# A change to a kernel

A Trainium2 kernel in Tile. Each change is traced through the code before it is run; then its result is given, and at the end why.

## The inputs

The reference program's inputs, by name, type and shape:

~~~text
L0_attn_hidden_states: float32 [8, 512, 256]
L0_attn_attention_mask: float32 [4, 256]
L0_attn_rel_embeddings: float32 [128, 256]
L0_attn_Wq: float32 [256, 256]
L0_attn_bq: float32 [256]
L0_attn_Wk: float32 [256, 256]
L0_attn_bk: float32 [256]
L0_attn_Wv: float32 [256, 256]
L0_attn_bv: float32 [256]
L0_attn_Wo: float32 [256, 256]
L0_attn_bo: float32 [256]
L0_attn_ln_scale: float32 [256]
L0_attn_ln_bias: float32 [256]
L0_ffn_W1: float32 [1024, 256]
L0_ffn_b1: float32 [1024]
L0_ffn_W2: float32 [256, 1024]
L0_ffn_b2: float32 [256]
L0_ffn_scale: float32 []
L1_attn_Wqkv: float32 [768, 256]
L1_attn_bqkv: float32 [768]
L1_attn_Wproj: float32 [256, 256]
L1_attn_bproj: float32 [256]
L1_ffn_router_weight: float32 [32, 256]
L1_ffn_router_bias: float32 [32]
L1_ffn_gate_w: float32 [32, 128, 256]
L1_ffn_up_w: float32 [32, 128, 256]
L1_ffn_down_w: float32 [32, 256, 128]
L1_ffn_shared_gate_w: float32 [256, 256]
L1_ffn_shared_up_w: float32 [256, 256]
L1_ffn_shared_down_w: float32 [256, 256]
~~~

## The kernel

This version passes the check below. Parts that the changes do not touch are left out, as marked.

~~~python
from collections import deque
from contextlib import ExitStack
from functools import partial
import numpy as np
import concourse.bass as bass
import concourse.tile as tile
from concourse import mybir
from concourse._compat import with_exitstack
from concourse.masks import make_identity
F32 = mybir.dt.float32
I32 = mybir.dt.int32
U32 = mybir.dt.uint32
AF = mybir.ActivationFunctionType
ALU = mybir.AluOpType
AX = mybir.AxisListType
PSUM = bass.MemoryType.PSUM
DRAM = bass.MemoryType.DRAM
P = 128
B, S, H = 8, 512, 256
NT = S // P
NK = H // P
NH, HD = 16, 16
NG = 4
# ... lines 24 to 29 stand in the diff
FF = 1024
NF = FF // P
NE = 32
TOPK = 4
ROUTE_SCALE = 2.5
LOW = -3.0e38
NTOK = B * S
NB = B * NT
NS = NTOK * TOPK // P + NE
TILES = 8
ROW = 264
def _batch_norm_stats(nc, pool, tiles, eps, mhalf):
    n = len(tiles)
    mv = pool.tile([P, n, 2], F32, tag=f"mv{n}", name="mv")
    for i, t in enumerate(tiles):
        st = pool.tile([P, 6], F32, tag="bnst", name="st", bufs=4)
        nc.vector.bn_stats(st, t)
        nc.vector.bn_aggr(mv[:, i, :], st)
    var = pool.tile([P, n], F32, tag=f"var{n}", name="var")
    nc.vector.tensor_scalar(var, mv[:, :, 1], eps, None, ALU.add)
    rstd = pool.tile([P, n], F32, tag=f"rstd{n}", name="rstd")
    nc.gpsimd.tensor_tensor(rstd, var, mhalf[:, :n], ALU.pow)
    return mv, rstd
def _normalize(nc, out, x, mv, rstd, i):
    nc.vector.tensor_scalar(out, x, mv[:, i, 0:1], rstd[:, i : i + 1], ALU.subtract, ALU.mult)
class _Evacuate:
    def __init__(self, nc, pattern="av"):
        self.nc, self.pattern, self.n = nc, pattern, 0
    def __call__(self, out, in_):
        on = self.pattern[self.n % len(self.pattern)]
        self.n += 1
        if on == "a":
            self.nc.scalar.copy(out, in_)
        else:
            self.nc.vector.tensor_copy(out, in_)
def _transpose_rows(nc, psum, evac, outT, tiles, ident):
    n = len(tiles)
    for k in range(NK):
        pt = psum.tile([P, S], F32, tag="misc", name="pt")
        for i, t in enumerate(tiles):
            nc.tensor.transpose(pt[:, i * P : (i + 1) * P], t[:, k * P : (k + 1) * P], ident)
        evac(outT[:, k, :], pt[:, : n * P])
def _l0_attention(nc, tc, a, x, ident, mhalf, carry, prefetch):
    with ExitStack() as ctx:
        pool = lambda name, bufs, **kw: ctx.enter_context(tc.tile_pool(name=name, bufs=bufs, **kw))
        wp = pool("a_w", 1)
        dram = pool("a_dram", 1, space=DRAM)
        ps_a = pool("a_psa", 2, space=PSUM)
        ps_s = pool("a_pss", 2, space=PSUM)
        ps_t = pool("a_pst", 2, space=PSUM)
        ps_c = pool("a_psc", 1, space=PSUM)
        ps_m = pool("a_psm", 1, space=PSUM)
        evac = _Evacuate(nc)
        wqk = carry.tile([P, 2, NK, NH, 32], F32, tag="w1", name="wqk")
        wq, wk = wqk[:, 0], wqk[:, 1]
        wv = wp.tile([P, NK, H], F32, tag="wv", name="wv")
        wo = carry.tile([P, NC, H], F32, tag="wo", name="wo")
        posw = carry.tile([P, 2, NG, W], F32, tag="w2", name="pos")
        posc, posp = posw[:, 0], posw[:, 1]
        bias = wp.tile([P, 4, NG], F32, tag="bias", name="bias")
        xns = [carry.tile([P, NT, H], F32, tag=f"xn{n}", name=f"xn{n}") for n in range(3)]
        xnT = carry.tile([P, NK, S], F32, tag="xnT0", name="xnT")
        def load(b):
            nc.sync.dma_start(x[b], a["x"][b].rearrange("(t p) c -> p t c", p=P))
        def misc(name):
            if now < 0:
                return ps_t.tile([P, S], F32, tag="pst", name=name)
            return ps_m.tile([P, S], F32, tag="misc", name=name)
        def busy(n, w):
            idle = misc("idle")
            for _ in range(n):
                nc.tensor.matmul(idle, w[:, :P], w[:, :S], start=True, stop=True)
        def turn(b, k):
            pt = misc("pt")
            for t in range(NT):
                nc.tensor.transpose(pt[:, t * P : (t + 1) * P], xns[b % 3][:, t, k * P : (k + 1) * P], ident)
            evac(xnT[:, k, :], pt)
        now = -1
        shift = [dram.tile([4 * P, 2 * W], F32, tag=f"shift{n}", name=f"shift{n}") for n in range(NSHIFT)]
        sm, rows = {}, {}
        vs = [wp.tile([P, NT, 2, NH // 2, 2 * HD], F32, tag=f"v{n}", name=f"v{n}") for n in range(2)]
        winc, cleared = [None] * (2 * NT), list(vs)
        for p in range(2):
            for i, width in ((0, S + 2 * P), (1, S + 3 * P)):
                w = wp.tile([P, 2, width], F32, tag=f"winc{i}{p}", name="winc")
                cleared.append(w)
                winc[2 * i + p], winc[2 * (NT - 1 - i) + p] = w[:, :, :S], w[:, :, width - S :]
        def values(b, t):
            pv = misc("pv")
            for k in range(NK):
                nc.tensor.matmul(
                    pv[:, :H], xnT[:, k, t * P : (t + 1) * P], wv[:, k, :], start=k == 0, stop=k == NK - 1
                )
            by_head = lambda w: w.rearrange("p (h d) -> p h d", d=HD)
            for o in range(2):
                s = slice(o * H // 2, (o + 1) * H // 2)
                nc.vector.tensor_tensor(
                    vs[b % 2][:, t, o, :, HD * o : HD * o + HD], by_head(pv[:, s]), by_head(rows["bv"][:, s]), ALU.add
                )
# ... lines 129 to 144 stand in the diff
                for m in (n, n + 1):
                    nc.scalar.activation(sm[b, g][m], pqs[n], AF.Identity, bias=bias[:, m, g : g + 1], scale=scale)
            return [partial(half, wq, 0, -SCALE), partial(half, wk, 2, 1.0)]
        first = projection(0, 0)
        with tc.tile_pool(name="a_pos", bufs=1) as pp:
            b_rows = {n: pp.tile([P, NH, 32], F32, tag=n, name=n) for n in ("bq", "bk")}
            relT = pp.tile([P, NK, P], F32, tag="relT", name="relT")
            oh = pp.tile([P, 2, W], F32, tag="oh", name="oh")
            tail = pp.tile([P, 2], F32, tag="tail", name="tail")
            nc.sync.dma_start(wk.rearrange("p k h e -> p k (h e)"), a["wk_pad"].rearrange("(k p) m -> p k m", p=P))
            nc.sync.dma_start(relT, a["relT"].rearrange("(k p) m -> p k m", p=P))
            nc.scalar.dma_start(b_rows["bk"].rearrange("p h e -> p (h e)"), a["bk_pad"].partition_broadcast(P))
            nc.sync.dma_start(wq.rearrange("p k h e -> p k (h e)"), a["wq_pad"].rearrange("(k p) m -> p k m", p=P))
            nc.scalar.dma_start(b_rows["bq"].rearrange("p h e -> p (h e)"), a["bq_pad"].partition_broadcast(P))
            nc.sync.dma_start(oh, a["onehot"].rearrange("t p w -> p t w"))
            nc.scalar.dma_start(tail, a["tail"])
            nc.sync.dma_start(wv, a["wv"].rearrange("(k p) m -> p k m", p=P))
            for name in ("bv", "bo", "ln_scale", "ln_bias"):
                rows[name] = (wp if name == "bv" else carry).tile([P, H], F32, tag=name, name=name)
            nc.sync.dma_start(rows["bv"], a["bv"].partition_broadcast(P))
            aside = wp.tile([P, 2, P], F32, tag="aside", name="aside")
            nc.sync.dma_start(aside[:, 0, :], a["later"])
            nc.sync.dma_start(aside[:, 1, :], a["earlier"])
            zeros = pp.tile([P, 8 * W], F32, tag="zeros", name="zeros")
            nc.gpsimd.memset(zeros, 0.0)
            for d in shift:
                nc.sync.dma_start(d.rearrange("(p q) w -> p (q w)", p=P), zeros)
# ... lines 172 to 176 left out
            def normalized(pool, b):
                stats = []
                def measure(t):
                    stats.append(_batch_norm_stats(nc, pool, [x[b][:, i, :] for i in (t, t + 1)], 1e-5, mhalf))
# ... lines 181 to 183 left out
                return [partial(f, t) for f in (measure, norm) for t in (0, 2)]
            ready = normalized(pp, 0)
            measure, norm = ready[:2], ready[2:]
            def position_keys(lhsT, out):
                ps = misc("pk_ps")
# ... lines 189 to 196 left out
            def products():
                for (w, name), e0 in (((wq, "bq"), HD), ((wk, "bk"), HD + 2)):
                    for n, f in enumerate(ends):
                        e = e0 + n
                        for part in (w[:, 0], w[:, 1], b_rows[name]):
                            prod = pp.tile([P, NH, HD], F32, tag="prod", name="prod", bufs=4)
                            nc.gpsimd.tensor_tensor(prod, part[:, :, :HD], f, ALU.mult)
                            nc.vector.tensor_reduce(
                                part[:, :, e : e + 1].rearrange("p h e -> p (h e)"), prod, AX.X, ALU.add
                            )
                            yield
            pb = ps_m.tile([P, S], F32, tag="misc", name="pb")
            def bias_columns(n, name, e):
# ... lines 210 to 212 left out
                for g in range(NG):
                    c = NG * n + g
                    nc.tensor.matmul(
                        pb[:, c : c + 1],
                        row[:, 4 * g : 4 * g + 4, :].rearrange("p h e -> p (h e)"),
                        ident[:, 0:1],
# ... lines 219 to 221 left out
            with tc.manual_schedule():
# ... lines 223 to 227 left out
                for n, c in enumerate((P - 1, 0)):
                    f = pp.tile([P, NH, HD], F32, tag=f"end{n}", name=f"end{n}")
                    position_keys(lambda k: relT[:, k, c : c + 1].to_broadcast([P, P]), f)
                    ends.append(f)
                position_keys(lambda k: relT[:, k, :], pk[:, :, :HD])
                some = products()
                next(some)
                norm[0]()
                next(some)
                measure[1]()
                next(some)
                norm[1]()
                for g in range(NG):
                    for t, dst in ((0, posc), (1, posp)):
                        pe = ps_a.tile([P, S], F32, tag="psa", name="pe")
                        nc.tensor.matmul(
                            pe[:, :W], pk[:, 4 * g : 4 * g + 4, :].rearrange("p h e -> p (h e)"), oh[:, t, :], start=True, stop=True
                        )
                        nc.scalar.mul(dst[:, g, :], pe[:, :W], (1.0, -SCALE)[t])
                for t, dst in ((0, posc), (1, posp)):
                    nc.vector.tensor_copy(
                        dst[:, :, W - 1], tail[:, t : t + 1].to_broadcast([P, NG])
                    )
                for _ in range(3):
                    next(some)
                turn(0, 0)
                turn(0, 1)
                values(0, 0)
                values(0, 1)
                bias_columns(0, "bq", HD + 2)
                bias_columns(1, "bq", HD + 3)
                for _ in some:
# ... lines 260 to 269 stand in the diff
                for w in cleared[3:]:
                    nc.vector.memset(w, 0.0)
        sb = pool("a_sb", 2)
        ctx_ps = ps_c.tile([P, S], F32, tag="ctx", name="ctx_ps")
        def near(i):
            lo, hi = max(0, i - 1), min(NT, i + 2)
            return lo, hi, (lo - i + 1) * P, (hi - i + 1) * P
        steps = [(b, g, i, p) for b in range(B) for g in range(NG) for i in range(NT) for p in range(2)]
        wins, totals = {}, {}
        reads, adds = [], []
# ... lines 280 to 289 stand in the diff
            b, g, i, p = steps[u]
            s = sm[b, g]
            pas = [ps_a.tile([P, S], F32, tag="psa", name="pa") for j in range(2)]
            for t, (src, pos) in enumerate(((s[0], posc), (s[2], posp))):
                for pa, rs in zip(pas, heads(p)):
                    nc.tensor.matmul(
                        pa[:, t * W : (t + 1) * W], src[rs, i * P : (i + 1) * P], pos[rs, g, :], start=True, stop=True
                    )
                if t == 0 and between is not None:
                    between()
            st = sb.tile([P, 4, W], F32, tag="strip", name="strip", bufs=3)
            for j in range(2):
                nc.scalar.copy(st[:, 2 * j : 2 * j + 2, :].rearrange("p t w -> p (t w)"), pas[j])
            own = sb.tile([P, 2, 2, P], F32, tag="own", name="own", bufs=3)
            nc.gpsimd.tensor_tensor(
                own,
                aside.unsqueeze(2).to_broadcast([P, 2, 2, P]),
                st[:, :, W - 1 : W].rearrange("p (j t) o -> p t j o", t=2).to_broadcast([P, 2, 2, P]),
                ALU.mult,
            )
            d = shift[u % NSHIFT]
            nc.sync.dma_start(
                bass.AP(d.tensor, d.offset + P + 1, [[2 * W, P], [2 * W * P, 4], [1, W - 1]]), st[:, :, : W - 1]
            )
            wc = winc[u % (2 * NT)]
            wk_ = sb.tile([P, 2, WIN], F32, tag="winp", name="winp", bufs=8)
            def read():
                lo, hi, c0, c1 = near(i)
                for t, dst in ((1, wk_[:, :, c0:c1]), (0, wc[:, :, lo * P : hi * P])):
                    nc.sync.dma_start(
                        dst,
                        bass.AP(
                            d.tensor,
                            d.offset + t * 2 * W * P + P + c0,
                            [[2 * W - 1, P], [4 * W * P, 2], [1, c1 - c0]],
                        ),
                    )
            def add():
                for t, dst in ((1, wk_[:, :, P : 2 * P]), (0, wc[:, :, i * P : (i + 1) * P])):
                    nc.gpsimd.tensor_tensor(dst, dst, own[:, t], ALU.add)
            reads.append(read)
            adds.append(add)
            if len(reads) > 1:
                reads.pop(0)()
            if len(adds) > 2:
                adds.pop(0)()
            wins[u] = wc, wk_
        def products(n):
# ... lines 338 to 365 stand in the diff
            low = sb.tile([P, 1], F32, tag="low", name="low", bufs=6)
            nc.vector.tensor_tensor_reduce(e, sc, wins[n][0][:, j, :], 1.0, -LOW, ALU.add, ALU.min, low)
            r = 2 * p + j
            r = 2 * r + g % 2
            nc.scalar.activation(e, e, AF.Exp, bias=low, scale=-1.0, accum_out=totals[b, g // 2][:, i, r : r + 1])
            return e
        def turned(es):
            banks = [ps_t.tile([P, S], F32, tag="pst", name="et_ps") for _ in range(2)]
            for j, e in enumerate(es):
                for m in range(NT):
                    for f, bank in enumerate(banks):
                        rs, c = slice(64 * f, 64 * f + 64), (j * NT + m) * 64
                        nc.tensor.transpose(bank[:, c : c + 64], e[rs, m * P : (m + 1) * P], ident[rs, rs])
            et = sb.tile([P, 2, 2, NT, 64], F32, tag="et", name="et", bufs=4)
            for f, bank in enumerate(banks):
                nc.vector.tensor_copy(et[:, f].rearrange("p j m q -> p (j m q)"), bank)
            return [et[:, :, j] for j in range(2)]
        def weigh(n, ets, part):
            b, g, i, _ = steps[n]
            odd = g % 2 == 1
            for m in range(2 * part, 2 * part + 2):
                for r, et in enumerate(ets):
                    nc.tensor.matmul(
                        ctx_ps[32 * r : 32 * r + 32, i * P : (i + 1) * P],
                        vs[b % 2][:, m, g % 2, g // 2 * 4 + r, :],
                        et[:, :, m, :],
                        start=m == 0 and i == 0 and not odd,
                        stop=m == NT - 1 and odd,
                        skip_group_check=True,
                    )
            if part == 0 or i < NT - 1 or not odd:
# ... lines 397 to 400 left out
            nc.vector.reciprocal(rec, totals.pop((b, g // 2)))
# ... lines 402 to 405 left out
            quotients[b].append(partial(divide, b, c, wide))
        def divide(b, c, wide):
            spread = ps_m.tile([P, S], F32, tag="misc", name="spread")
            for i in range(NT):
                nc.tensor.transpose(spread[:, i * P : (i + 1) * P], wide[:, i, :], ident)
            nc.vector.tensor_tensor(c, c, spread, ALU.mult)
            cns[b].append(c)
        def finish(b):
            xn = xns[b % 3]
            stats = []
            def out(t, bank, pool):
                po = bank("po")
                for g in range(NC):
                    nc.tensor.matmul(
                        po[:, :H], cns[b][g][:, t * P : (t + 1) * P], wo[:, g, :], start=g == 0, stop=g == NC - 1
                    )
                nc.vector.tensor_tensor(xn[:, t, :], xn[:, t, :], po[:, :H], ALU.add)
                nc.gpsimd.tensor_tensor(xn[:, t, :], xn[:, t, :], rows["bo"], ALU.add)
            def measure(t, bank, pool):
                stats.append(_batch_norm_stats(nc, pool, [xn[:, i, :] for i in (t, t + 1)], 1e-7, mhalf))
            def norm(first, bank, pool):
                for t in (first, first + 1):
                    _normalize(nc, xn[:, t, :], xn[:, t, :], *stats[first // 2], t - first)
                    nc.gpsimd.tensor_tensor(xn[:, t, :], xn[:, t, :], rows["ln_scale"], ALU.mult)
                    nc.gpsimd.tensor_tensor(xn[:, t, :], xn[:, t, :], rows["ln_bias"], ALU.add)
                    nc.gpsimd.tensor_tensor(x[b][:, t, :], x[b][:, t, :], xn[:, t, :], ALU.add)
            return [*[partial(out, t) for t in range(NT)], *[partial(f, t) for f in (measure, norm) for t in (0, 2)]]
        plan, quotients = {}, {b: deque() for b in range(B)}
        def slot(steps, fs):
            for n, f in zip(steps, fs):
                plan.setdefault(n, []).append(f)
# ... lines 437 to 456 stand in the diff
                    load(3 + u)
                if u < AHEAD - 1:
                    busy(1, posc[:, 0:2].rearrange("p g w -> p (g w)"))
            es, ets = None, deque()
            for now in range(len(steps) + 3):
                n = now
                if n < len(steps):
                    b, g, i, p = steps[n]
# ... lines 465 to 471 stand in the diff
                        strips(n + AHEAD, more)
                    else:
                        if more is not None:
                            more()
# ... lines 476 to 485 stand in the diff
                    es = new
                if n % 2 and len(ets) >= 4:
                    four = [ets.popleft() for _ in range(4)]
                    weigh(n - 3, four, 0)
                elif n % 2 == 0 and n >= 4:
                    weigh(n - 4, four, 1)
                for f in plan.pop(n, ()):
                    f()
                for f in prefetch.get(n - len(steps), ()):
                    f(misc, sb)
            for n in sorted(plan):
                for f in plan[n]:
                    f()
    return rest
class _FFN:
    def __init__(self, nc, tc, a, x, ident, mhalf, carry, dram, rows):
        self.nc, self.tc, self.a, self.x, self.ident, self.mhalf = nc, tc, a, x, ident, mhalf
        self.carry, self.rows = carry, rows
        self.evac = _Evacuate(nc)
        self.b1 = carry.tile([P, NF], F32, tag="b1", name="b1")
        self.b2 = carry.tile([P, H], F32, tag="b2", name="b2")
        self.scale = carry.tile([P, 1], F32, tag="scale", name="scale")
        self.token_rows = [dram.tile([16, H], F32, tag=f"token_rows{n}", name=f"token_rows{n}") for n in range(2)]
        self.xn, self.xnT, self.stats, self.w = {}, {}, {}, {}
    def constants(self, *_):
        nc, a = self.nc, self.a
# ... lines 512 to 522 left out
    def prefetch(self):
        return {
            -200: [self.constants],
            -12: [self.load],
            -8: [partial(self.measure, 0)],
            -6: [partial(self.norm, 0)],
            -5: [partial(self.turn, 0, 0)],
            -4: [partial(self.turn, 0, 1)],
# ... lines 531 to 533 left out
    def measure(self, b, bank, pool):
# ... lines 535 to 537 left out
    def norm(self, b, bank, pool):
# ... lines 539 to 549 left out
    def spread_first(self, *_):
        self.first = self.even_rows(0, 0, self.carry, "xn2")
    def spread(self, b, pool):
        even = [self.even_rows(b, 0, pool, "even0") if b else self.first, self.even_rows(b, 1, pool, "even1")]
# ... lines 554 to 556 left out
    def turn(self, b, k, bank, pool):
        nc = self.nc
        if k == 0:
            self.xnT[b] = (pool if b else self.carry).tile([P, NK, S], F32, tag="xnT" if b else "xnT0", name="xnT")
        xnT = self.xnT[b]
        pt = bank("pt")
        for t in range(NT):
            nc.tensor.transpose(pt[:, t * P : (t + 1) * P], self.xn[b][:, t, k * P : (k + 1) * P], self.ident)
        self.evac(xnT[:, k, :], pt)
        if k == NK - 1:
            self.odd = self.carry.tile([P, NK, 8], F32, tag="odd", name="odd", bufs=2)
            nc.vector.tensor_scalar(self.odd, xnT[:, :, 2:17:2], self.scale, None, ALU.mult)
    def fold(self, b, n):
        nc = self.nc
        even, w1, w2 = self.w[b]
        for i in range(4):
            if n < 2:
                cols = slice(i * H, (i + 1) * H)
# ... lines 575 to 587 left out
    def run(self, rest, after):
        nc, tc, x, rows = self.nc, self.tc, self.x, self.rows
        with ExitStack() as ctx:
# ... lines 591 to 593 left out
            ps_h = pool("f_psh", 3, space=PSUM)
            ps_o = pool("f_pso", 2, space=PSUM)
            ps_m = pool("f_psm", 3, space=PSUM)
            filled = []
            def bank(name):
                return ps_m.tile([P, S], F32, tag="misc", name=name)
            empty = wp.tile([P, ROW], F32, tag="empty", name="empty")
            spare = wp.tile([P, NS], I32, tag="spare", name="spare")
            def hidden(b, f):
                ph = ps_h.tile([P, S], F32, tag="psh", name="ph")
                for k in range(NK):
                    nc.tensor.matmul(
                        ph, self.w[b][1][:, k, f * P : (f + 1) * P], self.xnT[b][:, k, :], start=k == 0, stop=k == NK - 1
# ... lines 607 to 615 left out
            def fill(n):
                part = slice(n * NS // B, (n + 1) * NS // B)
                to = rows.rearrange("(s p) c -> p s c", p=P)[:, part]
                filled.append(nc.sync.dma_start(to, empty.unsqueeze(1).to_broadcast([P, NS // B, ROW])))
            def number():
                with nc.allow_non_contiguous_dma(reason="a column of rows"):
                    filled.append(
# ... lines 623 to 626 left out
            with tc.manual_schedule():
# ... lines 628 to 632 left out
                for b in range(B):
                    hT = sb.tile([P, NF, S], F32, tag="hT", name="hT")
                    for f in range(NF):
                        hidden(b, f)
                        if rest:
                            rest.pop(0)(bank, sb)
# ... lines 639 to 651 left out
                        if f == 0:
                            self.measure(b + 1, bank, sb)
                        elif f == 2:
                            self.norm(b + 1, bank, sb)
# ... lines 656 to 659 left out
                        elif f in (4, 5):
                            self.turn(b + 1, f - 4, bank, sb)
# ... lines 662 to 671 left out
class _L1Inputs:
# ... lines 673 to 694 left out
    def norm(self, u):
        rstd, shift = self.stats.pop(u)
        xl = self.xl[u] = self.wp.tile([P, NT, H], F32, tag="xl", name="xl")
        for t, rows in enumerate(_halves(self.x, u)):
# ... lines 699 to 701 left out
class _Recorded:
    def __init__(self, engine):
        self.engine, self.last = engine, None
    def __getattr__(self, name):
        def call(*args, **kw):
            self.last = getattr(self.engine, name)(*args, **kw)
            return self.last
        return call
def _l1(nc, tc, a, x, out, ident, mhalf, rows, results, filled, inputs, early):
    U = B
    seen = lambda u: 4 if u % 4 < 2 else 8
    with ExitStack() as ctx:
# ... lines 714 to 716 left out
        sb = routing.enter_context(tc.tile_pool(name="m_sb", bufs=2, side="right"))
        ap = attention.enter_context(tc.tile_pool(name="b_sb", bufs=1))
        ps_a = routing.enter_context(tc.tile_pool(name="m_psa", bufs=2, space=PSUM))
        ps_d = routing.enter_context(tc.tile_pool(name="m_psd", bufs=3, space=PSUM))
        ps_u = routing.enter_context(tc.tile_pool(name="m_psu", bufs=1, space=PSUM))
        ps_o = routing.enter_context(tc.tile_pool(name="m_pso", bufs=1, space=PSUM))
# ... lines 723 to 726 left out
        for half in range(2):
            s = slice(half * P, (half + 1) * P)
# ... lines 729 to 734 left out
            shared.append((gate, up, down))
# ... lines 736 to 744 left out
        rb, before, earlier, pages = (consts[n] for n in ("router_bias", "before", "earlier", "pages"))
# ... lines 746 to 759 left out
        def after(ins, others):
            info = mybir.DependencyInfo(mybir.DependencyClass.Sync, mybir.DependencyReason.DATA)
            for o in others:
                tc.add_manual_dep(ins.ins, o.ins.name, info, reason="rows of DRAM")
        def scatter(group, to, index, source, last):
            ins = nc.gpsimd.indirect_dma_start(
                to, bass.IndirectOffsetOnAxis(ap=index, axis=0), source, None, bounds_check=last
            )
            tc.declare_no_dep(ins.ins, group=group, reason="rows are distinct")
            tc.add_to_no_dep_group(group, ins.ins)
            if group == "results":
                tc.declare_no_dep(ins.ins, group="gathers", reason="rows gathered are finished")
            if group == "rows":
                after(ins, filled)
            scattered[group].append(ins)
            return ins
        waiting = deque()
        def pace(free=False):
            for _ in range(min(2, len(waiting))):
                ins = waiting.popleft()()
                if not free:
                    after(ins, [vec.last])
        def busy(n, behind=()):
            idle = quick("idle")
            for _ in range(n):
                ins = nc.tensor.matmul(idle, inputs.wqkv[:, 0, :P], inputs.wqkv[:, 1, :S], start=True, stop=True)
                if behind:
                    after(ins, behind)
# ... lines 788 to 793 left out
        prods, sums, sc, softs, values, turned = {}, {}, {}, {}, {}, {}
# ... lines 795 to 802 left out
        def turn1(u, c):
# ... lines 804 to 806 left out
            for t in range(NT):
                nc.tensor.transpose(pt[:, t * P : (t + 1) * P], inputs.xl[u][:, t, c * P : (c + 1) * P], ident)
            nc.scalar.copy(xlT[u][:, c, :], pt)
        def project(u, c):
            to, tag, bufs = ((q, "q", 3), (k, "k", 6))[c // NK]
            if c % NK == 0:
                to[u] = ap.tile([P, NK, S], F32, tag=tag, name=tag, bufs=bufs)
            pq = quick("pq")
            for i in range(NK):
                nc.tensor.matmul(
                    pq, inputs.wqkv[:, i, c * P : (c + 1) * P], xlT[u][:, i, :], start=i == 0, stop=i == NK - 1
                )
            nc.scalar.activation(to[u][:, c % NK, :], pq, AF.Identity, bias=inputs.bcol[:, c : c + 1])
# ... lines 820 to 843 left out
        def summed(u, g):
            ps = quick("ps")
            for c in range(NK):
                for j in range(4):
                    nc.tensor.matmul(
# ... lines 849 to 853 left out
                        skip_group_check=True,
# ... lines 855 to 857 left out
        def scored(u, g):
            if g == 0:
                sc[u] = ap.tile([P, 8, NT * NH], F32, tag="sc", name="sc")
            pt = quick("pts")
            for t in range(NT):
                nc.tensor.transpose(pt[:, t * P : (t + 1) * P], sums[u, g][:, t * P : (t + 1) * P], ident)
            nc.scalar.copy(
                sc[u][:, 4 * g : 4 * g + 4, :].rearrange("p j (t h) -> p t j h", h=NH),
                pt.rearrange("p (t j e) -> p t j e", t=NT, e=32)[:, :, :, :NH],
            )
        def softmax1(u):
            s = sc[u][:, : seen(u), :]
# ... lines 870 to 873 left out
        def softmax2(u):
            s = sc[u][:, : seen(u), :]
# ... lines 876 to 879 left out
        def weighted(u, m):
            n, r = of_row(u, m)
            values[u, m] = w = ap.tile([P, NT, H], F32, tag="value", name="value", bufs=3)
            vec.tensor_tensor(
# ... lines 884 to 886 left out
                sc[u][:, m, :].rearrange("p (r c) -> p r c", r=2).unsqueeze(3).to_broadcast([P, 2, 2 * NH, HD]),
                ALU.mult,
            )
        def gathered(u, m):
            if m == 0:
                turned[u] = [ps_o.tile([P, S], F32, tag=f"pso{c}", name=f"ao{c}") for c in range(NK)]
            w, last = values.pop((u, m)), m == seen(u) - 1
            for c, ps in enumerate(turned[u]):
                for t in range(NT):
                    nc.tensor.matmul(
                        ps[:, t * P : (t + 1) * P],
                        w[:, t, c * P : (c + 1) * P],
                        ident,
                        start=m == 0 and t == 0,
                        stop=last,
                        is_transpose=True,
                        skip_group_check=True,
                    )
            if last:
                aoT = ap.tile([P, NK, S], F32, tag="aoT", name="aoT")
                for c, ps in enumerate(turned[u]):
# ... lines 908 to 933 left out
        def norm2(u):
            mv, rstd = stats.pop(u)
# ... lines 936 to 938 left out
            for t, part in enumerate(_halves(x, u)):
                nc.scalar.activation(
                    xn[u][:, t, :], part, AF.Identity, bias=shift[:, t : t + 1], scale=rstd[:, t : t + 1]
# ... lines 942 to 944 left out
        def turn2(u):
            xT[u] = (sb if u + 1 < U else keep).tile([P, NK, S], F32, tag="xT", name="xT", bufs=1)
            for c in range(NK):
                pt = quick("pt2")
                for t in range(NT):
                    nc.tensor.transpose(pt[:, t * P : (t + 1) * P], xn[u][:, t, c * P : (c + 1) * P], ident)
# ... lines 951 to 962 left out
        def route(u):
            scores = scores_of.pop(u)
# ... lines 965 to 1016 left out
        def count(u):
# ... lines 1018 to 1020 left out
            whole = sb.tile([NE, 1], I32, tag="whole", name="whole")
            vec.tensor_scalar(whole, ps[:NE, :1], float(P - 1), None, ALU.add)
            vec.tensor_scalar(whole, whole, -P, None, ALU.bitwise_and)
            vec.tensor_copy(room[:, u + 1 : u + 2], whole)
            more = sb.tile([NE, 1], F32, tag="more", name="more")
            vec.tensor_tensor(more, room[:, u + 1 : u + 2], room[:, u : u + 1], ALU.subtract)
            mores[u] = more
        def take(u):
            ps, more = slow("pb"), mores.pop(u)
            base = ps[:NE, :1]
            nc.tensor.matmul(base, earlier[:NE, :NE], more, start=True, stop=False)
# ... lines 1032 to 1037 left out
            vec.tensor_tensor(tab[:, 3:4], base, more, ALU.add)
            back = sb.tile([NE, 1], F32, tag="back", name="back")
            vec.scalar_tensor_tensor(back, more, 0.0, tab[:, 2:3], ALU.is_gt, ALU.mult)
            vec.tensor_tensor(lead[:, u + 1 : u + 2], lead[:, u : u + 1], back, ALU.subtract)
            tabs[u] = tab
        def send(u):
            (sel, w, share), tab = chosen.pop(u), tabs.pop(u)
# ... lines 1045 to 1047 left out
            for i in range(4):
                nc.tensor.matmul(by[:, i, :], tab[:, i : i + 1].to_broadcast([NE, P]), ident[:NE, :NE], start=True, stop=True)
# ... lines 1050 to 1065 left out
            slot = sb.tile([P, NT, TOPK], I32, tag="slot", name="slot")
            vec.tensor_scalar(slot, top[:, :, :TOPK], 1.0, None, ALU.subtract)
# ... lines 1068 to 1077 left out
            vec.scalar_tensor_tensor(
                pay[:, :, :, H + 1], weight, ROUTE_SCALE, share.unsqueeze(2).to_broadcast([P, NT, TOPK]), ALU.mult, ALU.mult
            )
            vec.tensor_copy(pay[:, :, :, H].bitcast(I32), dest[:, NT * u : NT * u + NT, :])
            for t in range(NT):
                for i in range(TOPK):
                    waiting.append(
                        partial(scatter, "rows", rows, slot[:, t, i : i + 1].bitcast(U32), pay[:, t, i, :], NS * P - 1)
# ... lines 1086 to 1116 left out
        def experts():
# ... lines 1118 to 1127 left out
            for c, width in enumerate((P, NS - P)):
                nc.tensor.matmul(
                    ps[:, c * P : c * P + width],
                    index[:, c : c + 1].to_broadcast([P, P]),
                    ident[:, :width],
# ... lines 1133 to 1138 left out
        def at(time, f, *args):
            events.append((time, len(events), partial(f, *args)))
        def hop(f, *args, first, then):
            made = []
            def begin():
                made.append(f(*args))
                next(made[0])
            at(first, begin)
            at(then, lambda: next(made[0], None))
        def prepare(u, t):
            for c in range(NK):
                at(t + 0.6 * c, turn1, u, c)
            for c in range(2 * NK):
                at(t + 1.6 + 1.9 * c + (17 if c >= NK and t > 0 else 0), project, u, c)
# ... lines 1153 to 1184 left out
        def routed(u, t, n):
# ... lines 1186 to 1194 left out
            if u + 2 == U:
                late_shared.append(u)
# ... lines 1197 to 1202 left out
            hop(count, u, first=t + 23.4 + late / 2, then=t + 25.0 + late)
            if u + 2 != U:
                at(t + (30.9 if rear else 19.6 if n == 8 else 18.9), gated, u, 0)
            hop(take, u, first=t + 26.0 + late, then=t + 27.8 + late)
# ... lines 1207 to 1210 left out
            hop(send, u, first=t + 28.0 + late, then=t + 30.5 + late * 1.8)
            for r in range(2 if u + 2 != U else 0):
                hop(add_shared, u, r, first=t + 32.6 + late + r, then=t + 36.5 + late * 2 + 0.7 * r)
# ... lines 1214 to 1231 left out
        with tc.manual_schedule():
            while events and events[0][0] < start[U]:
                events.pop(0)[2]()
# ... lines 1235 to 1240 left out
        with tc.manual_schedule():
# ... lines 1242 to 1253 left out
            for ins in scattered["rows"][-5::2]:
                busy(2, [ins])
        routing.close()
        tp = pool("m_t", 2)
        ps_r = pool("m_psr", 2, space=PSUM)
        ps_t = pool("m_pst", 2, space=PSUM)
        ps_e = pool("m_pse", 2, space=PSUM)
        ps_y = pool("m_psy", 2, space=PSUM)
        def fetch(s):
            r = tp.tile([P, ROW], F32, tag="r", name="r", bufs=TILES + 3)
            ins = nc.sync.dma_start(r, rows[s * P : (s + 1) * P, :])
            after(ins, scattered["rows"][-16:])
            return r
        def numbers(s):
            _, found = nc.values_load_multi_w_load_instructions(
# ... lines 1269 to 1272 left out
                skip_runtime_bounds_check_because="all but the bits of an expert's number are masked out",
            )
            return dict(enumerate(found, s))
        def spread(r):
            pt = ps_r.tile([P, S], F32, tag="psr", name="ptr")
            for k in range(NK):
                nc.tensor.transpose(pt[:, k * P : (k + 1) * P], r[:, k * P : (k + 1) * P], ident)
# ... lines 1280 to 1293 left out
        def turned_hidden(hid):
            pt = ps_t.tile([P, S], F32, tag="pst", name="pth")
            nc.tensor.transpose(pt[:, :P], hid, ident)
# ... lines 1297 to 1306 left out
        def gather(u, t, sent):
# ... lines 1308 to 1310 left out
            ins = nc.sync.dma_start(
# ... lines 1312 to 1314 left out
            tc.declare_no_dep(ins.ins, group="results", reason="its results are those sent")
            tc.add_to_no_dep_group("gathers", ins.ins)
            after(ins, sent)
        def add(b, t, part):
            w = z[b, t]
            if part == 0:
                nc.vector.tensor_tensor(w[:, :2, :], w[:, :2, :], w[:, 2:, :], ALU.add)
            else:
                to = _halves(x, b)[t]
                nc.vector.tensor_tensor(to, to, w[:, part - 1, :], ALU.add)
# ... lines 1325 to 1332 left out
        def finish(b, s):
            sent = scattered["results"][-16:]
            for t in range(NT):
                beside.setdefault(s + 3 + 3 * t, []).append(partial(gather, b, t, sent))
                for part in range(3):
                    beside.setdefault(s + 8 + 3 * t + part, []).append(partial(add, b, t, part))
            for r in range(2):
                beside.setdefault(s + 22 + r, []).append(partial(put, b, (r,)))
        with tc.manual_schedule():
            tiles, which, rTs, made, hidTs = {}, {}, {}, {}, {}
            weights = lambda s: store[:, bass.ds(which[s], 1), :].rearrange("p e c -> p (e c)")
            for s in range(TILES):
                tiles[s] = fetch(s)
            for s in range(-3, NS):
# ... lines 1347 to 1350 left out
                if 0 <= s + 2 < NS:
                    if (s + 2) % 8 == 0:
                        which.update(numbers(s + 2))
                    made[s + 2] = expert_hidden(weights(s + 2), rTs.pop(s + 2))
                if 0 <= s + 1 < NS:
                    hidTs[s + 1] = turned_hidden(made.pop(s + 1))
                if s < 0:
                    continue
                result(weights(s), tiles.pop(s), hidTs.pop(s))
                for f in beside.pop(s, []):
                    f()
                n, more = divmod(s + 2 - NE, S * TOPK // P)
                if 0 < n < B and more == 0:
# ... lines 1364 to 1369 left out
            for t in range(NT):
                for part in range(3):
                    add(B - 1, t, part)
                put(B - 1, t)
@with_exitstack
def decoder_kernel(ctx: ExitStack, tc: tile.TileContext, a: dict, out: bass.AP):
    nc = tc.nc
    keep = ctx.enter_context(tc.tile_pool(name="keep", bufs=1))
    x = []
    for b in range(B):
        x.append(keep.tile([P, NT, H], F32, tag=f"x{b}", name=f"x{b}"))
    nc.scalar.dma_start(x[0], a["x"][0].rearrange("(t p) c -> p t c", p=P))
    ident = keep.tile([P, P], F32, tag="ident", name="ident")
    make_identity(nc, ident)
    mhalf = keep.tile([P, 8], F32, tag="mhalf", name="mhalf")
    nc.gpsimd.memset(mhalf, -0.5)
    dram = ctx.enter_context(tc.tile_pool(name="sorted", bufs=1, space=DRAM))
    rows = dram.tile([NS * P, ROW], F32, tag="rows", name="rows")
    results = dram.tile([(NTOK * TOPK + NS * P), H], F32, tag="results", name="results")
    with ExitStack() as carried:
        carry = carried.enter_context(tc.tile_pool(name="carry", bufs=1))
        ffn = _FFN(nc, tc, a, x, ident, mhalf, carry, dram, rows)
        rest = _l0_attention(nc, tc, a, x, ident, mhalf, carry, ffn.prefetch())
        with tc.tile_pool(name="early", bufs=1, side="right") as early:
# ... lines 1394 to 1396 left out
            _l1(nc, tc, a, x, out, ident, mhalf, rows, results, filled, inputs, early)
# ... lines 1398 to 1402 left out
def _constants():
    onehot = np.zeros((2, P, W), np.float32)
    j = np.arange(W - 1)
    for t, r in enumerate((127 - j, j - 127)):
# ... lines 1407 to 1418 left out
    before = (i[None, :] < i[:, None]).astype(np.float32).reshape(16)
# ... lines 1420 to 1438 left out
def _experts(gate, up, down):
    first = np.concatenate([gate, up], axis=1).transpose(0, 2, 1).reshape(NE, NK, P, H).transpose(0, 2, 1, 3)
    return np.concatenate([first.reshape(NE, P, NK * H), down.transpose(0, 2, 1)], axis=2)
# ... lines 1442 to 1486 left out
~~~

## The check

Each version is built for the chip and then run in the instruction-level simulator with its race detector on. The run must end, and the outputs must be finite and agree with the reference within bounds. A version can fail by a data race, a semaphore race, a deadlock, NaN or inf, wrong values, a read of memory that it has not written, or a refusal by the build. The simulator fills memory that was never written with NaN and refuses most reads of bytes that still belong to an earlier tile. Tile gives a tile its slot at its first write; tiles of one tag take their slots in the order in which the code first writes them, while other ready work may be reordered; a deadlock over slots is found when the kernel is built.

## Change 1, to the kernel above

~~~diff
--- before.py
+++ after.py
@@ -24,6 +24,7 @@
 NC = NG // 2
 W = 256
 WIN = 3 * P
+SYNC = mybir.DependencyInfo(mybir.DependencyClass.Sync, mybir.DependencyReason.DATA)
 NSHIFT = 4
 AHEAD = 5
 SCALE = 1.0 / float(np.sqrt(np.float32(48.0)))
@@ -129,16 +130,16 @@
         def projection(b, g):
             pqs = {}
             def half(w, n, scale, part):
-                if part == 0:
-                    pq = pqs[n] = misc("pq")
-                    for k in range(NK):
-                        nc.tensor.matmul(
-                            pq,
-                            w[:, k, 4 * g : 4 * g + 4, :].rearrange("p h e -> p (h e)"),
-                            xnT[:, k, :],
-                            start=k == 0,
-                            stop=k == NK - 1,
-                        )
+                if part < NK:
+                    if part == 0:
+                        pqs[n] = misc("pq")
+                    nc.tensor.matmul(
+                        pqs[n],
+                        w[:, part, 4 * g : 4 * g + 4, :].rearrange("p h e -> p (h e)"),
+                        xnT[:, part, :],
+                        start=part == 0,
+                        stop=part == NK - 1,
+                    )
                     return
                 if n == 0:
                     sm[b, g] = [sb.tile([P, S], F32, tag=f"sm{m}", name=f"sm{m}") for m in range(4)]
@@ -260,10 +261,12 @@
                     pass
                 values(0, 2)
                 values(0, 3)
-                first[0](0)
+                for k in range(NK):
+                    first[0](k)
                 bias_columns(2, "bk", HD)
                 bias_columns(3, "bk", HD + 1)
-                first[1](0)
+                for k in range(NK):
+                    first[1](k)
                 flat = bias.rearrange("p n g -> p (n g)")
                 nc.vector.tensor_scalar(flat[:, : 2 * NG], pb[:, : 2 * NG], -SCALE, None, ALU.mult)
                 nc.vector.tensor_copy(flat[:, 2 * NG :], pb[:, 2 * NG : 4 * NG])
@@ -280,10 +283,10 @@
         cns = {b: [] for b in range(B)}
         rest = []
         def project(b, g):
-            def whole(f):
-                f(0)
-                f(1)
-            return [partial(whole, f) for f in projection(b, g)]
+            def last(f):
+                f(NK - 1)
+                f(NK)
+            return [part for f in projection(b, g) for part in (partial(f, 0), partial(last, f))]
         def heads(p):
             return [slice(32 * r, 32 * r + 32) for r in (2 * p, 2 * p + 1)]
         def strips(u, between=None):
@@ -338,28 +341,39 @@
             b, g, i, p = steps[n]
             s = sm[b, g]
             scs = [ps_s.tile([P, S], F32, tag="pss", name="sc") for j in range(2)]
+            fence = near_keys(n, scs, 0)
             cut = i * P
             def part(side_, c0, c1):
                 for sc, rs in zip(scs, heads(p)):
                     nc.tensor.matmul(
-                        sc[:, c0:c1], s[side_][rs, cut : cut + P], s[2 + side_][rs, c0:c1], start=c0 == 0, stop=False,
+                        sc[:, c0:c1], s[side_][rs, cut : cut + P], s[2 + side_][rs, c0:c1], start=False, stop=False,
                         skip_group_check=True,
                     )
             parts = [partial(part, side_, c0, c1) for side_, c0, c1 in ((0, 0, cut), (1, cut, S)) if c0 < c1]
-            return scs, parts
-        def near_keys(n, j, sc):
+            return scs, parts, fence
+        def near_keys(n, scs, turn_, fence=None):
             i = steps[n][2]
             lo, hi, c0, c1 = near(i)
             for m in range(lo, hi):
-                nc.tensor.matmul(
-                    sc[:, m * P : (m + 1) * P],
-                    wins[n + 2 * (m - i)][1][:, j, (i - m + 1) * P : (i - m + 2) * P],
-                    ident,
-                    start=False,
-                    stop=m == hi - 1,
-                    is_transpose=True,
-                    skip_group_check=True,
-                )
+                for j, sc in enumerate(scs):
+                    f = (j + turn_) % 2
+                    rs = slice(64 * f, 64 * f + 64)
+                    piece = nc.tensor.matmul(
+                        sc[:, m * P + 64 * f : m * P + 64 * f + 64],
+                        wins[n + 2 * (m - i)][1][rs, j, (i - m + 1) * P : (i - m + 2) * P],
+                        ident[rs, rs],
+                        start=turn_ == 0 and m == lo,
+                        stop=turn_ == 1 and m == hi - 1,
+                        is_transpose=True,
+                        skip_group_check=True,
+                    )
+                    if turn_ and m == lo and j == 0:
+                        tc.add_manual_dep(piece.ins, fence.ins.name, SYNC, reason="halves of the array share a bank")
+            if turn_:
+                return None
+            fence = nc.scalar.nop()
+            tc.add_manual_dep(fence.ins, piece.ins.name, SYNC, reason="halves of the array share a bank")
+            return fence
         def weights(n, j, sc):
             b, g, i, p = steps[n]
             e = sb.tile([P, S], F32, tag="e", name="e", bufs=4)
@@ -437,20 +451,20 @@
         for b in range(B):
             n = 8 * NG * b
             for g in range(1, NG):
-                slot((n + 8 * g - 8, n + 8 * g - 7), project(b, g))
+                slot([max(n + 8 * g - 9 + m, 0) for m in range(4)], project(b, g))
             slot((n + 21, n + 35), [lambda b=b: quotients[b].popleft()()] * 2)
             done = finish(b)
             if b + 1 == B:
                 rest.extend(done)
                 continue
-            slot((n + 36, n + 37, n + 38, n + 39, n + 40, n + 41, n + 48, n + 49), [partial(f, misc, sb) for f in done])
-            slot((n + 24, n + 25), project(b + 1, 0))
-            slot(range(n + 26, n + 30), [partial(values, b + 1, t) for t in range(NT)])
-            slot((n + 20, n + 22), [partial(turn, b + 1, k) for k in range(NK)])
+            slot((n + 36, n + 37, n + 38, n + 43, n + 40, n + 47, n + 48, n + 49), [partial(f, misc, sb) for f in done])
+            slot(range(n + 23, n + 27), project(b + 1, 0))
+            slot(range(n + 27, n + 31), [partial(values, b + 1, t) for t in range(NT)])
+            slot((n + 19, n + 20), [partial(turn, b + 1, k) for k in range(NK)])
             slot((n - 8, n - 7, n, n + 1) if b else (0, 1, 8, 9), normalized(sb, b + 1))
         with tc.manual_schedule():
             for f in first:
-                f(1)
+                f(NK)
             for u in range(AHEAD):
                 strips(u)
                 if u >= 2:
@@ -465,7 +479,7 @@
                     if (i, p) == (0, 0):
                         if g % 2 == 0:
                             totals[b, g // 2] = sb.tile([P, NT, 8], F32, tag="totals", name="totals", bufs=2)
-                    scs, parts = products(n)
+                    scs, parts, fence = products(n)
                     parts.pop(0)()
                     more = parts.pop() if parts else None
                     if n + AHEAD < len(steps):
@@ -476,10 +490,8 @@
                         for todo in (reads, adds):
                             if todo:
                                 todo.pop(0)()
-                    new = []
-                    for j in range(2):
-                        near_keys(n, j, scs[j])
-                        new.append(weights(n, j, scs[j]))
+                    near_keys(n, scs, 1, fence)
+                    new = [weights(n, j, sc) for j, sc in enumerate(scs)]
                 if n <= len(steps):
                     if es:
                         ets.extend(turned(es))
~~~

### Trace

1. The hunks, in order.
- `SYNC`: a Sync/DATA dependency constant.
- `half`: the matmul group into `pqs[n]` (tag `misc`) is split into one call per `part` < NK = 2. The activations move to part 2.
- Prologue: `first[0](k)` and `first[1](k)` run for k = 0, 1.
- `project`: returns four pieces: wq part 0, wq `last`, wk part 0, wk `last`.
- `products`: calls `near_keys(n, scs, 0)` first, the `part` matmuls become `start=False`, and a fence is returned.
- `near_keys`: 64-row transposes into `scs` (pool `ps_s`, tag `pss`, 2 banks), a ScalarE nop and two manual dependencies.
- Slots: new steps for `project`, `done`, `values` and `turn`, all users of the one `misc` bank of `ps_m` (`bufs` 1) once `now >= 0`.
- `f(NK)` replaces `f(1)`. The main loop calls turn 1 and then both `weights`.

2. Prologue. `now = -1`, so `misc("pq")` draws from `ps_t`, which has 2 slots. The wq tile takes one and the wk tile the other. Both are read by `f(NK)` at the start of the manual schedule, before `busy` takes a `pst` tile. Part 2 fails `part < NK` and reaches the activations. This closes.

3. Is the single `misc` bank requested while a `pq` is half accumulated? For b = 0, g = 1 the steps are max(-1+m, 0) = 0, 0, 1, 2. g = 2 gives 7 to 10, g = 3 gives 15 to 18, and `project(b+1, 0)` gives n+23 to n+26. The wq tile is held over n-1..n, n+7..n+8, n+15..n+16 and n+23..n+24. The wk tile is held over n+1..n+2, n+9..n+10, n+17..n+18 and n+25..n+26.
The other `misc` users, relative to their own batch's n, are:
- `turn` at n+19 and n+20.
- `divide` at n+21, and at n+35, which is the next n+3.
- `values` at n+27 to n+30.
- `out` at n+36, n+37, n+38 and n+43, which are the next n+4, +5, +6 and +11.
None lies inside a held pair. For b = 1 (n = 32), g = 1 begins at step 31, after `values(1, 3)` at 30. `measure`, `norm` and `normalized` use no PSUM. No slot cycle appears in the attention plan.

4. Prefetch on the same bank. `self.turn` runs at steps 251 and 252 of 256. The last projection (b = 7, n = 224, g = 3) ends at 242, and `divide` runs at 245. The slot n+35 = 259 lies beyond `range(259)` and runs in the leftover loop, as before.

5. Order of `done`. The list is out0 to out3, measure0, measure2, norm0, norm2, at n+36, 37, 38, 43, 40, 47, 48, 49. measure0 needs tiles 0 and 1, written at +36 and +37. measure2 needs out3 at +43 and runs at +47. `stats` is appended in order 0, 2. `cns[b][1]` exists from n+35. `xns[b % 3]` is next rewritten by `normalized(b+3)`, whose norms run at n+64 and later, after +49.

6. `xnT` is one tile. `turn(b+1, 0)` at n+19 follows the last read for batch b, the wk `last` at n+18. `project(b+1, 0)` at n+23 follows both turns. `values(b+1)` ends at n+30, long before the next turn at n+51. `norm` of b+1 ran at n+1 (9 for b = 0), ahead of n+19.

7. `sm` timing. `strips(u + 5)` first needs `sm[b, g]` at step n+8g-5, and the projection ends at n+8g-6. For the next batch the need is at n+27 and the end is at n+26. The `sm{m}` tags have 2 slots. Group g is allocated at n+8g-8, after `products` of group g-2 finished at n+8g-9.

8. Are the `wins` read by turn 0 ready? At step n the index reaches n+2. `wins[n+2]` was set by `strips` at step n-3, its `read` ran in `strips(n+3)`, and its `add` ran in `strips(n+4)` at step n-1. At the tail, `strips(255)` runs at step 250, and reads and adds drain at 251 and 252. Step 252 (i = 2, p = 0) needs `wins[254]`, whose add is popped at step 251, before it. Step 253 needs `wins[255]`, added at 252. Tag `winp` with 8 slots holds n-2..n+5 at turn 1, which is 8.

9. Accumulation bits in `scs`. In turn 0, j = 0 has f = 0 and writes columns m·128..+64 of bank 0 from array rows 0 to 63. j = 1 has f = 1 and writes columns m·128+64..+128 of bank 1 from rows 64 to 127. The lhsT is [64, 128], so the output covers all 128 partitions. `start` is true at m = lo for each bank. The Trainium skill, "PSUM — Partial Sum Buffer", states that a first matmul clears the bits of the whole bank on the quadrants written, that an fp32 transpose sets bits, and that later matmuls add where bits are set and overwrite where they are clear. So the `part` matmuls add onto the transposed halves and overwrite the rest of columns 0..511, stale data included. Turn 1 then adds the other halves. Every near column receives one transpose and one score, so the sum is unchanged.

10. Do different row tiles meet in one bank? The same page warns that TensorE writes from different row tiles into one bank need software synchronisation. Bank 0 receives, in order:
- rows 0 to 63 (turn 0);
- `part` on `heads(p)[0]`, rows 0 to 31 for p = 0 and rows 64 to 95 for p = 1;
- rows 64 to 127 (turn 1).
Bank 1 receives rows 64 to 127, then rows 32 to 63 (p = 0) or 96 to 127 (p = 1), then rows 0 to 63.

11. What the fence orders. The nop waits on the last piece of turn 0, and the first piece of turn 1 waits on the nop. The Trainium skill, "TensorE: Matmul & The Clock Gate", states that matmuls start and finish in program order, so all of turn 0 precedes all of turn 1. The `part` matmuls carry no dependency on the fence.

12. Step 0 (p = 0, i = 0, lo = 0, hi = 2). The last turn-0 piece writes bank 1 from rows 64 to 127. `parts.pop(0)()` then issues rows 0 to 31 into bank 0, and rows 32 to 63 into bank 1, columns 0..511. The bank-1 write comes from a disjoint row tile, on the same quadrants, two instructions later, with only queue order between them. The intervening matmul uses rows 0 to 31, disjoint from both, so all three can be in the array together. At step 1 (p = 1) bank 0 has the mirror case, rows 0 to 63 followed by rows 64 to 95. The earlier version used the full `ident` here, whose rows overlap every tile. Parts before turn 1 have the same exposure: at p = 0, rows 0 to 31 write bank 0 ahead of rows 64 to 127, and the fence does not wait for the parts.

13. Weighing. Slots, index timing and accumulation close in steps 3 to 9. A builder refusal of the nop or of the accumulation flags is possible, but no printed line shows one. The unordered row-tile writes into one `pss` bank stand in the printed lines and arise at step 0 on every schedule. The forecast is a PSUM bank conflict reported as a data race.

Verdict before the run: it fails with a data race (chance of passing: 30 in 100).

### Result

The version passed the check. It also gave the right result on a Trainium2 chip.

## Why change 1 passed

A near version read memory that it had not written, or went out of bounds:

~~~text
RuntimeError: Attempt to read data for psum tensor sc_465 (id: 41) accessed memory that's potentially conflicting with
  - sc_455 (line 342, id: 37)
~~~

From that version to this one (the hunks that bear on the fault; 7 others are left out):

~~~diff
--- before.py
+++ after.py
@@ -76,5 +77,5 @@
         dram = pool("a_dram", 1, space=DRAM)
         ps_a = pool("a_psa", 2, space=PSUM)
-        ps_s = pool("a_pss", 1, space=PSUM)
+        ps_s = pool("a_pss", 2, space=PSUM)
         ps_t = pool("a_pst", 2, space=PSUM)
         ps_c = pool("a_psc", 1, space=PSUM)
@@ -340,10 +341,8 @@
             b, g, i, p = steps[n]
             s = sm[b, g]
-            near_keys(n, [ps_s.tile([P, S], F32, tag=f"pss{j}", name="sc") for j in range(2)], 0)
-            scs = []
+            scs = [ps_s.tile([P, S], F32, tag="pss", name="sc") for j in range(2)]
+            fence = near_keys(n, scs, 0)
             cut = i * P
             def part(side_, c0, c1):
-                if not scs:
-                    scs.extend(ps_s.tile([P, S], F32, tag=f"pss{j}", name="sc") for j in range(2))
                 for sc, rs in zip(scs, heads(p)):
                     nc.tensor.matmul(
~~~

The weak place is the two `pss` banks, each built at every step from three groups of matmuls: turn 0 of `near_keys`, the `part` matmuls and turn 1. Only `start=turn_ == 0 and m == lo` clears a bank's bits. The `part` matmuls add onto turn 0's halves and overwrite the other columns, and turn 1 adds onto what they wrote, as the Trainium skill, "PSUM — Partial Sum Buffer", describes. All three groups must therefore name the same tiles, and the single `scs = [ps_s.tile(...)]` ensures it.

The near version gave turn 0 one pair of tiles, then took a second pair in `part` with `scs.extend(...)` under the same one-slot tags `pss{j}`. The second pair landed on the same banks, which still held the bytes that turn 0 had written for the first pair. The message says so: `sc_465` read memory of `sc_455`, which it places at line 342, the line that made the tiles of turn 0. The reader was likely a `part` matmul adding with `start=False`; the message does not name it, and that flag is not printed for the near version. This rule comes from the message.

For row tiles, the same page reports collisions between different row tiles of one tiling mode. Here that pair is the 64-row halves of turns 0 and 1, which `fence` orders. The `part` matmuls use 32-row operands, one row tile per bank, which is likely why they raised nothing. The page also quotes a general warning about different row tiles in one bank, and does not say how tiles of different sizes are ordered. The evidence is a silent race detector and a right result on the chip.

The trace in hindsight. Steps 12 and 13 went wrong. Step 10 listed the writers correctly and cited a warning that the page does carry, "writes from different row tiles into one bank need software synchronisation", but left out that the measured collision is between row tiles of one tiling mode. Step 12 then paired a turn-0 piece with a `part` matmul and claimed "all three can be in the array together", which neither cited page states for tiles of different sizes.

The printed slices show the difference: `slice(64 * f, 64 * f + 64)` in `near_keys` against `slice(32 * r, 32 * r + 32)` in `heads`. Sorted by size, the only pair of equal size and different rows within a step's bank is turn 0 against turn 1, which step 11 had already closed. Step 13 forecast a data race from this unsupported overlap, and none was reported.

The counts in steps 2 to 9 hold, except the last one in step 8. A `winp` tile takes its slot at its first write, which is its `read` in the next call of `strips`, so at turn 1 the tag holds n-2..n+4, which is 7 of its 8 slots. Step 9 relied on one `scs` for all three groups without naming that line as the protection.

To carry over. When a PSUM sum is split over several groups of matmuls, check that every `start=False` matmul writes the same tile as the one with `start=True`. Before forecasting a row-tile collision in a bank, sort its writers by tile size: the measured collision is between row tiles of one tiling mode, and writers of different sizes are an open question, not a certain fault.
